# A change to a kernel

A Trainium2 kernel in raw Bass for eight cores. Each change is traced through the code before it is run; then its result is given, and at the end why.

## The inputs

From the reference program:

~~~python
kernel_name = 'mk_seq_preln_d1_jaxref_2048_5c7816'
def setup_inputs(seed: int = 0):
    np.random.seed(seed)
    _w = jnp.asarray
    def _L0_attn_setup():
        import jax, jax.numpy as jnp
        import numpy as np
        B, S, H = (2, 2048, 2048)
        NH, HD = (16, H // 16)
        WINDOW = 1024
        THETA = 10000.0
        EPS = 1e-06
        def rmsnorm(x, w):
            var = jnp.mean(jnp.square(x), axis=-1, keepdims=True)
            return x * jax.lax.rsqrt(var + EPS) * w
        def rope(x, cos, sin):
            d2 = x.shape[-1] // 2
            x1, x2 = (x[..., :d2], x[..., d2:])
            c = cos[None, :, None, :]
            s = sin[None, :, None, :]
            return jnp.concatenate([x1 * c - x2 * s, x2 * c + x1 * s], axis=-1)
        key = jax.random.key(seed)
        k1, k2, k3 = jax.random.split(key, 3)
        sc = 1.0 / np.sqrt(H)
        return {'hidden_states': jax.random.normal(k1, (B, S, H), dtype=jnp.float32), 'Wqkv': jax.random.normal(k2, (H, 3 * H), dtype=jnp.float32) * sc, 'q_norm_w': jnp.ones((H,), dtype=jnp.float32), 'k_norm_w': jnp.ones((H,), dtype=jnp.float32), 'Wo': jax.random.normal(k3, (H, H), dtype=jnp.float32) * sc}
    _L0_attn_in = _L0_attn_setup()
    def _L0_ffn_setup():
        import jax, jax.numpy as jnp
        import numpy as np
        def ternary_quantize(t, threshold, scale):
            return jnp.where(t > threshold, scale, jnp.where(t < -threshold, -scale, 0.0)).astype(t.dtype)
        key = jax.random.key(seed)
        k1, k2, k3 = jax.random.split(key, 3)
        B, S, D = (4, 4096, 2048)
        x = jax.random.normal(k1, (B, S, D), dtype=jnp.float32)
        weight = jax.random.normal(k2, (D, D), dtype=jnp.float32) * 0.02
        rram_variation = jax.random.normal(k3, (D, D), dtype=jnp.float32) * 0.05
        return {'x': x, 'weight': weight, 'rram_variation': rram_variation}
    _L0_ffn_in = _L0_ffn_setup()
    _d = {
        "L0_attn_hidden_states": _L0_attn_in["hidden_states"],
        "L0_attn_Wqkv": _L0_attn_in["Wqkv"],
        "L0_attn_q_norm_w": _L0_attn_in["q_norm_w"],
        "L0_attn_k_norm_w": _L0_attn_in["k_norm_w"],
        "L0_attn_Wo": _L0_attn_in["Wo"],
        "L0_ffn_weight": _L0_ffn_in["weight"],
        "L0_ffn_rram_variation": _L0_ffn_in["rram_variation"],
    }
    _x0 = _d["L0_attn_hidden_states"]
    _d["L0_attn_hidden_states"] = jax.random.normal(jax.random.fold_in(jax.random.key(seed), 1), (1, 8192, 2048), dtype=_x0.dtype)
    del _x0
    return _d
~~~

## The kernel

This version passes the check below. Parts that the changes do not touch are left out, as marked.

~~~python
import numpy as np
import ml_dtypes
import concourse.bass as bass
import concourse.mybir as mybir
from concourse.bass_utils import run_bass_kernel_spmd
F32 = mybir.dt.float32
BF16 = mybir.dt.bfloat16
AF = mybir.ActivationFunctionType
ALU = mybir.AluOpType
bfdt = ml_dtypes.bfloat16
NCORES = 8
S, D = 8192, 2048
NH = 16
NT = 16
NQ = 8
LN_EPS = 1e-5
RMS_EPS = 1e-6
THETA = 10000.0
NEG = -1e30
V0, Q0, K0, V1, V2, V3, END = 0, 16, 48, 112, 128, 144, 160
BLOCKS = ([(8, V0, Q0)] + [(c, Q0 + 8 * c, Q0 + 8 * (c + 1)) for c in range(4)]
          + [(4 + c, K0 + 16 * c, K0 + 16 * (c + 1)) for c in range(4)]
          + [(9, V1, V2), (10, V2, V3), (11, V3, END)])
HEADS = [12, 13, 14, 15, 0, 1, 2, 3, 4, 5, 6, 7, 8, 9, 10, 11]
POS = {h: p for p, h in enumerate(HEADS)}
VLAG = 1
NSTEP = NH * NQ
NPAIR = NSTEP // 2
NFF = 64
NFF_B = 44
NFF_K = 56
FF_LATE = {6: 56, 7: 57, 8: 58, 9: 59, 15: 60, 16: 61, 17: 62, 18: 63}
FF_AT = {}
ROPEQ_AT = {}
# ... lines 35 to 49 left out
def build_nc():
    nc = bass.Bass("TRN2", target_bir_lowering=False)
    x_d = nc.dram_tensor("x_all", [NT * 128, D], F32, kind="ExternalInput").ap()
    wqkv_d = nc.dram_tensor("wqkv", [12, 128, 8192], F32, kind="ExternalInput").ap()
    wo_d = nc.dram_tensor("wo", [4, 128, 8192], F32, kind="ExternalInput").ap()
    wfT_d = nc.dram_tensor("wfT", [4, 128, 8192], F32, kind="ExternalInput").ap()
    rrT_d = nc.dram_tensor("rrT", [4, 128, 8192], F32, kind="ExternalInput").ap()
    qkw_d = nc.dram_tensor("qkw", [128, 2 * NH], F32, kind="ExternalInput").ap()
    cos_d = nc.dram_tensor("cosT", [128, 2048], F32, kind="ExternalInput").ap()
    sin_d = nc.dram_tensor("sinT", [128, 2048], F32, kind="ExternalInput").ap()
    role_d = nc.dram_tensor("role", [1, 1], mybir.dt.int32, kind="ExternalInput").ap()
    mask_d = nc.dram_tensor("mask", [128, 1280], BF16, kind="ExternalInput").ap()
    y_d = nc.dram_tensor("y", [NQ * 128, D], F32, kind="ExternalOutput").ap()
    vhbm = nc.dram_tensor("vhbm", [3, 128, 8192], BF16, kind="Internal").ap()
    qhbm = nc.dram_tensor("qhbm", [NH, 128, 1024], BF16, kind="Internal").ap()
    ffhbm = nc.dram_tensor("ffhbm", [4, 128, 8192], BF16, kind="Internal").ap()
    ident_dram = nc.inline_tensor(np.eye(128, dtype=bfdt), name="ident_c")
    ones_dram = nc.inline_tensor(np.ones((128, 128), dtype=bfdt), name="ones_c")
    bias_np = np.tile(np.array([LN_EPS, RMS_EPS, 128.0 * RMS_EPS], dtype=np.float32)[None, :], (128, 1))
    bias_dram = nc.inline_tensor(bias_np, name="bias_c")
    def sb(name, shape, dtype):
        return nc.alloc_sbuf_tensor(name, shape, dtype).ap()
    RA = sb("RA", [128, 32768], BF16)
    RB = sb("RB", [128, 32768], BF16)
    RC = sb("RC", [128, 16384], BF16)
    RW = sb("RW", [128, 16384], BF16)
    stg = sb("stg", [128, 4096], BF16)
    sq = sb("sq", [128, 1024], F32)
    tmp = sb("tmp", [128, 1024], BF16)
    ident = sb("ident", [128, 128], BF16)
# ... lines 80 to 92 left out
    ps = nc.alloc_psum_tensor("ps", [128, 4096], F32).ap()
    psb = ps.bitcast(BF16)
# ... lines 95 to 97 left out
    RA32, RB32, RC32, RW32 = (r.bitcast(F32) for r in (RA, RB, RC, RW))
    stg32 = stg.bitcast(F32)
    def xslot(t):
        return RB32[:, 2048 * (t % 4):2048 * (t % 4 + 1)]
    def xln(t):
        return RB[:, 16384 + 2048 * (t % 2):16384 + 2048 * (t % 2 + 1)]
    def xlnT(d, tok, n):
        return RA[:, 2048 * d + tok:2048 * d + tok + n]
    def rows(region, width, off, stride, n, m):
        return bass.AP(region.tensor, off, [[width, 128], [stride, n], [1, m]])
    def bank(b):
        return ps[:, 512 * b:512 * (b + 1)]
    def bankb(b, n):
        return psb[:, 1024 * b:1024 * b + n]
    def vbank(g):
        return bank({END - 6: 5, END - 5: 6, END - 4: 5, END - 3: 6, END - 2: 7, END - 1: 7}.get(g, g % 3))
    def wslot(b):
        return RW[:, 8192 * (b % 2):8192 * (b % 2 + 1)]
    def kT(h, tok, n):
        return RB[:, 2048 * h + tok:2048 * h + tok + n]
    def qT(p, tok, n):
        return RC[:, 1024 * p + tok:1024 * p + tok + n]
    def vstg(n):
        return stg[:, 512 * (n % 4):512 * (n % 4 + 1)]
    QACC = [3, 4]
    KACC = [6, 7, 3, 4]
    ONESB = [5, 5, 5, 6, 7, 3]
# ... lines 125 to 128 left out
    k_hl = ([tmp[:, 512 * i:512 * (i + 1)] for i in range(2)] + [sq.bitcast(BF16)[:, 1024 + 512 * i:1536 + 512 * i] for i in range(2)]
# ... lines 130 to 133 left out
    def sqs(n):
        return sq[:, 512 * (n % 2):512 * (n % 2 + 1)]
    def fw(k):
        if k < NFF_B // 2:
            return RB32[:, 12288 + 1024 * (k % 2):12288 + 1024 * (k % 2 + 1)]
        return RC32[:, 4096 + 1024 * (k % 2):4096 + 1024 * (k % 2 + 1)]
    def fr(k):
        if k < NFF_B // 2:
            return RB32[:, 14336 + 1024 * (k % 2):14336 + 1024 * (k % 2 + 1)]
        return RC32[:, 6144 + 1024 * (k % 2):6144 + 1024 * (k % 2 + 1)]
    def fo(u):
        if u >= NFF_K:
            return stg[:, 2048 + 512 * (u % 4):2048 + 512 * (u % 4 + 1)]
        return stg[:, 512 * (u % 8):512 * (u % 8 + 1)]
    mask_first, mask_last, mask_all = RW[:, 0:128], RW[:, 128:256], RW[:, 256:1280]
    def sm(n):
        c = 640 + 1152 * (n % 2)
        return RW32[:, c:c + 1152]
    sqb = sq.bitcast(BF16)
    def place(n, l):
        if n % 2 == 0:
            return 8 if l == 4 else l - (l > 4)
        return 0 if l == 4 else l + (l < 4)
    def prob(n):
        if n % 7 == 2:
            return stg[:, 2560:3712]
        if n % 7 == 3:
            return sqb[:, 0:1152]
        o = (5888, 7040, 0, 0, 10752, 11904, 13056)[n % 7]
        return RW[:, o:o + 1152]
    def pT_place(m):
        return (stg, 4096, 0) if m % 2 == 0 else (RW, 16384, 8192)
    def pT_even(m):
        r, w, o = pT_place(m)
        return rows(r, w, o, 256, 8, 128)
    def pT_odd_words(m):
        r, w, o = pT_place(m)
        return rows(stg32 if w == 4096 else RW32, w // 2, (o + 384) // 2, 128, 8, 64)
    def pT_ninth_words(m):
        r, w, o = pT_place(m)
        return rows(stg32 if w == 4096 else RW32, w // 2, (o + 2048) // 2, 192, 2, 64)
    def pT_in(m, u):
        r, w, o = pT_place(m)
        c0, c1 = (0, 128) if u == 0 else (128, 256) if u == 9 else (0, 256)
        return r[:, o + 256 * u + c0:o + 256 * u + c1]
    VBASE = [0, 8192, 24576]
    def vtile(h, t):
        c, o = h // 4, 128 * (h % 4)
        if c == 3:
            return RC[:, 8192 + 512 * t + o:8192 + 512 * t + o + 128]
        return RA[:, VBASE[c] + 512 * t + o:VBASE[c] + 512 * t + o + 128]
    def scores(n):
        return ps[:, 0:1152] if n % 2 == 0 else ps[:, 1408:2560]
    WOB = [24576, 0, 8192, 16384]
    def x2(j, c0, n):
        return RA32[:, 2048 * j + c0:2048 * j + c0 + n]
    def xq(j):
        return stg[:, 2048 * (j % 2):2048 * (j % 2 + 1)]
    def ffw(c, d):
        if c < 2:
            return RW[:, 8192 * c + 512 * d:8192 * c + 512 * (d + 1)]
        return RB[:, 8192 * (c - 2) + 512 * d:8192 * (c - 2) + 512 * (d + 1)]
    def sem(name):
        return nc.alloc_semaphore(name)
# ... lines 198 to 202 left out
    pj_mm, pj_free = sem("pj_mm"), sem("pj_free")
    v0_spill = [sem(f"v0_spill{i}") for i in range(4)]
    v_spill = [sem(f"v_spill{i}") for i in range(4)]
# ... lines 206 to 218 left out
    q_back = [sem(f"q_back{i}") for i in range(2)]
    v_back = [sem(f"v_back{i}") for i in range(3)]
    s_mm, s_max, p_exp, p_rcp, p_out = (sem(n) for n in ("s_mm", "s_max", "p_exp", "p_rcp", "p_out"))
    even_pe, odd_pe, ninth_pe, even_out, odd_out, ninth_out, pv_mm, o_out = (
        sem(n) for n in ("even_pe", "odd_pe", "ninth_pe", "even_out", "odd_out", "ninth_out", "pv_mm", "o_out"))
    wo_in = [sem(f"wo_in{i}") for i in range(4)]
    xr_in = [sem(f"xr_in{i}") for i in range(8)]
    ff_back = [sem(f"ff_back{i}") for i in range(4)]
    wo_mm, x2_out, l2_bn, l2_aggr, l2_std, l2_thr, l2_gt, xq_out = (
        sem(n) for n in ("wo_mm", "x2_out", "l2_bn", "l2_aggr", "l2_std", "l2_thr", "l2_gt", "xq_out"))
# ... lines 229 to 231 left out
    with nc.Block() as block:
        @block.sync
        def _(e):
            e.dma_start(out=bias[:], in_=bias_dram.ap()).then_inc(c_in[0], 16)
            e.dma_start(out=role[:], in_=role_d).then_inc(c_in[4], 16)
            e.dma_start(out=xslot(0), in_=x_d[0:128, :]).then_inc(x_in[0], 16)
            e.dma_start(out=ident[:], in_=ident_dram.ap()).then_inc(c_in[1], 16)
            e.dma_start(out=xslot(1), in_=x_d[128:256, :]).then_inc(x_in[1], 16)
            e.dma_start(out=ones[:], in_=ones_dram.ap()).then_inc(c_in[2], 16)
            e.wait_ge(w_in[0][2], 16)
# ... lines 242 to 247 left out
            def ff_load(k):
                c, i = divmod(k, 8)
                if k >= 2:
                    e.wait_ge(ff_out, 2 * k - 2)
                e.dma_start(out=fw(k), in_=wfT_d[c][:, 1024 * i:1024 * (i + 1)]).then_inc(fw_in[k % 2], 16)
                e.dma_start(out=fr(k), in_=rrT_d[c][:, 1024 * i:1024 * (i + 1)]).then_inc(fr_in[k % 2], 16)
# ... lines 254 to 257 left out
            for g in range(Q0, V1):
# ... lines 259 to 261 left out
                for u in FF_AT.get(g, []):
# ... lines 263 to 266 left out
                    if u % 4 == 3:
                        q = u // 4
                        e.wait_ge(ff_out, u + 1)
                        e.dma_start(out=ffhbm[q // 4][:, 2048 * (q % 4):2048 * (q % 4 + 1)],
                                    in_=stg[:, 2048 * (q % 2):2048 * (q % 2 + 1)]).then_inc(ff_spill[q % 2], 16)
                if g in ROPEQ_AT:
                    p = ROPEQ_AT[g]
                    if p >= 4:
                        e.wait_ge(q_rope, p + 1)
                        e.dma_start(out=qhbm[p], in_=qT(p, 0, 1024)).then_inc(q_spill[p // 8], 16)
            e.wait_ge(ff_out, NFF_K)
            for g in range(V1, V3):
                c, t = 1 + (g - V1) // 16, g % 16
                if g < V1 + 4:
                    s = slice(512 * t, 512 * (t + 1))
                    e.dma_start(out=k_rawc[:, s], in_=cos_d[:, s]).then_inc(ktab_in[t], 16)
                    e.dma_start(out=k_raws[:, s], in_=sin_d[:, s]).then_inc(ktab_in[t], 16)
                e.wait_ge(pj_free, g + 1)
                e.dma_start(out=vhbm[c][:, 512 * t:512 * (t + 1)], in_=vstg(g)).then_inc(v_spill[g % 4], 16)
            e.wait_ge(pj_mm, V3)
            e.dma_start(out=RW[:, 0:1280], in_=mask_d).then_inc(mask_in, 16)
            e.wait_ge(k_rope, 32)
            e.dma_start(out=rows(RC, 16384, 4096, 1024, 4, 1024),
                        in_=bass.AP(qhbm.tensor, 4 * 131072, [[1024, 128], [131072, 4], [1, 1024]])).then_inc(q_back[0], 16)
            e.wait_ge(pj_mm, END)
            for i in range(4):
                e.wait_ge(v0_spill[i], 16 * 4)
                e.wait_ge(v_spill[i], 16 * 8)
            for c, n in ((0, 4), (1, 18)):
                e.wait_ge(pv_mm, n)
                e.dma_start(out=RA[:, VBASE[c]:VBASE[c] + 8192], in_=vhbm[c]).then_inc(v_back[c], 16)
            e.wait_ge(pv_mm, 32)
            e.dma_start(out=rows(RC, 16384, 8192, 1024, 8, 1024),
                        in_=bass.AP(qhbm.tensor, 8 * 131072, [[1024, 128], [131072, 8], [1, 1024]])).then_inc(q_back[1], 16)
            e.wait_ge(pv_mm, 48)
            e.dma_start(out=RA[:, VBASE[2]:VBASE[2] + 8192], in_=vhbm[2]).then_inc(v_back[2], 16)
            for j in (4, 5):
                e.dma_start(out=x2(j, 0, 2048), in_=x_d[1024 + 128 * j:1152 + 128 * j, :]).then_inc(xr_in[j], 16)
            for c, j0 in ((0, 0), (1, 2), (2, 6)):
                e.wait_ge(pv_mm, 64 + 32 * c)
                for j in (j0, j0 + 1):
                    e.dma_start(out=x2(j, 0, 2048), in_=x_d[1024 + 128 * j:1152 + 128 * j, :]).then_inc(xr_in[j], 16)
            for i in range(2):
                e.wait_ge(ff_spill[i], 16 * 7)
                e.wait_ge(ffl_spill[i], 16)
            e.dma_start(out=RW[:, 0:8192], in_=ffhbm[0]).then_inc(ff_back[0], 16)
            e.dma_start(out=RW[:, 8192:16384], in_=ffhbm[1]).then_inc(ff_back[1], 16)
            for j in range(NQ):
                e.wait_ge(xq_out, j + 1)
                e.dma_start_transpose(out=rows(RC, 16384, 128 * j, 1024, 16, 128), in_=xq(j)).then_inc(xq_T[j % 2], 16)
            e.wait_ge(wo_mm, 32)
            e.dma_start(out=RB[:, 0:8192], in_=ffhbm[2]).then_inc(ff_back[2], 16)
            e.dma_start(out=RB[:, 8192:16384], in_=ffhbm[3]).then_inc(ff_back[3], 16)
            for n in range(32):
                c, j = divmod(n, NQ)
                e.wait_ge(y_res, n + 1)
                e.dma_start(out=y_d[128 * j:128 * (j + 1), 512 * c:512 * (c + 1)],
                            in_=sq[:, 512 * (n % 2):512 * (n % 2 + 1)]).then_inc(y_out[n % 2], 16)
            e.wait_ge(y_out[0], 16 * 16)
            e.wait_ge(y_out[1], 16 * 16)
        @block.gpsimd
        def _(e):
# ... lines 329 to 348 left out
            def ffl_load(k):
                c, i = divmod(k, 8)
                e.dma_start(out=fw(k), in_=wfT_d[c][:, 1024 * i:1024 * (i + 1)]).then_inc(fwl_in[k % 2], 16)
                e.dma_start(out=fr(k), in_=rrT_d[c][:, 1024 * i:1024 * (i + 1)]).then_inc(frl_in[k % 2], 16)
            def ffl_store(q):
                e.wait_ge(ff_out, 4 * q + 4)
                e.dma_start(out=ffhbm[q // 4][:, 2048 * (q % 4):2048 * (q % 4 + 1)],
                            in_=stg[:, 2048:4096]).then_inc(ffl_spill[q % 2], 16)
# ... lines 357 to 364 left out
            def wo_load(c, k):
                e.dma_start(out=RB[:, WOB[c] + 2048 * k:WOB[c] + 2048 * (k + 1)],
                            in_=wo_d[c][:, 2048 * k:2048 * (k + 1)]).then_inc(wo_in[c], 16)
            for n in range(NSTEP):
# ... lines 369 to 371 left out
                if n >= 36 and n % 32 in (4, 8, 12, 16):
                    c = n // 32 - 1
                    e.wait_ge(s_mm, 32 * (c + 1))
                    wo_load(c, n % 32 // 4 - 1)
                if n in (106, 114, 122):
                    k = (n - 106) // 8
                    e.wait_ge(s_mm, 8 * (13 + k))
                    wo_load(3, k)
            e.wait_ge(s_mm, NSTEP)
            wo_load(3, 3)
        @block.tensor
        def _(e):
            e.wait_ge(c_in[1], 16)
            def w_wait(b, k):
                e.wait_ge(w_in[b % 2][k], 16 * (b // 2 + 1))
            def bank_free(g):
                if g >= 3:
                    e.wait_ge(pj_free, g - 2)
            def v_group(b, g, t):
                if g < END - 6:
                    bank_free(g)
                elif g == END - 6:
                    e.wait_ge(rms_std, 6)
                elif g in (END - 4, END - 3):
                    e.wait_ge(pj_free, g - 1)
                elif g == END - 1:
                    e.wait_ge(pj_free, g)
                for d in range(16):
                    if t == 0 and d % 4 == 0:
                        w_wait(b, d // 4)
                    m = e.matmul(vbank(g), xlnT(d, 128 * t, 128), wslot(b)[:, 512 * d:512 * (d + 1)],
                                 start=(d == 0), stop=(d == 15))
                m.then_inc(pj_mm, 1)
            def qk_group(b, g, hh, tok, first):
                bank_free(g)
                for d in range(16):
                    if first and d % 4 == 0:
                        w_wait(b, d // 4)
                    m = e.matmul(bank(g % 3), wslot(b)[:, 512 * d + 128 * hh:512 * d + 128 * (hh + 1)],
                                 xlnT(d, tok, 512), start=(d == 0), stop=(d == 15))
                m.then_inc(pj_mm, 1)
            def sum_rows(n, hl):
                if n == 0:
                    e.wait_ge(c_in[2], 16)
                e.wait_ge(hl_out, 2 * (n + 1))
                if n in (1, 2):
                    e.wait_ge(rms_std, n)
                e.matmul(bank(ONESB[n]), ones[:], hl[0], start=True, stop=False)
                e.matmul(bank(ONESB[n]), ones[:], hl[1], start=False, stop=True).then_inc(ones_mm, 1)
            e.wait_ge(c_in[4], 16)
            has_halo = e.value_load(role[0:1, 0:1])
            def program(halo):
# ... lines 424 to 459 left out
                def q_ap(n):
                    p, j = divmod(n, NQ)
                    return qT(p, 128 * j, 128)
                def s_part(n, base, k0, k1):
                    p, j = divmod(n, NQ)
                    cut = min(max(NQ - j, k0), k1) if not halo else k0
                    masked = [(0, mask_first)] if k0 == 0 and cut == 0 else []
                    if k1 == 9:
                        masked.append((8, mask_last))
                    if cut > k0:
                        m = e.matmul(ps[:, base + 128 * k0:base + 128 * cut], ident[:], mask_all[:, 0:128 * (cut - k0)],
                                     start=True, stop=cut == k1)
                    if cut < k1:
                        m = e.matmul(ps[:, base + 128 * cut:base + 128 * k1], q_ap(n), kT(HEADS[p], 128 * (j + cut), 128 * (k1 - cut)),
                                     start=cut == k0, stop=not masked)
                    for i, (u, mask) in enumerate(masked):
                        m = e.matmul(ps[:, base + 128 * u:base + 128 * (u + 1)], ident[:], mask, start=False, stop=i == len(masked) - 1)
                    return m
                def s_ready(n):
                    p, j = divmod(n, NQ)
                    if j == 0:
                        e.wait_ge(k_rope, 2 * (p + 1))
                    if n == 32:
                        e.wait_ge(q_back[0], 16)
                    if n == 64:
                        e.wait_ge(q_back[1], 16)
                def s_wide(n):
                    if n % 2:
                        s_ready(n)
                    if n % 2 == 0:
                        s_part(n, 0, 0, 4)
                        s_part(n, -128, 5, 9).then_inc(s_mm, 1)
                    else:
                        s_part(n, 1536, 0, 4)
                        s_part(n, 1408, 5, 9)
                def s_last(n):
                    if n % 2 == 0:
                        s_ready(n)
                        s_part(n, 512, 4, 5)
                    else:
                        s_part(n, 896, 4, 5).then_inc(s_mm, 1)
                e.wait_ge(mask_in, 16)
                e.wait_ge(pj_free, END - 6)
                def wo_part(n, p0, p1):
                    j, c = divmod(n, 4)
                    for p in range(p0, p1):
                        h = HEADS[p]
                        m = e.matmul(bank(n % 4), qT(p, 128 * j, 128), RB[:, WOB[c] + 512 * h:WOB[c] + 512 * (h + 1)],
                                     start=(p == 0), stop=(p == NH - 1))
                    if p1 == NH:
                        m.then_inc(wo_mm, 1)
                def pv_part(m):
                    p, j = divmod(2 * m, NQ)
                    e.wait_ge(even_out, m + 1)
                    e.wait_ge(odd_out, m + 1)
                    e.wait_ge(ninth_out, m + 1)
                    if m in (16, 32, 48):
                        e.wait_ge(v_back[m // 16 - 1], 16)
                    if m % 2 == 0 and m >= 2:
                        e.wait_ge(o_out, m // 2)
                    for u in (1, 0, 9, 2, 3, 4, 5, 6, 7, 8):
                        c0, c1 = (0, 128) if u == 0 else (128, 256) if u == 9 else (0, 256)
                        o = 3584 + 256 * (m % 2)
                        mm = e.matmul(ps[:, o + c0:o + c1], vtile(HEADS[p], j + u), pT_in(m, u), start=u == 1, stop=u == 8)
                    mm.then_inc(pv_mm, 2)
                def t_tile(col, n, l):
                    b = 128 * place(n, l)
                    return e.transpose(psb[:, col:col + 128], prob(n)[:, b:b + 128], ident[:])
                def t_even(m):
                    e.wait_ge(p_out, 2 * m + 1)
                    if m == 0:
                        e.wait_ge(pj_free, END - 3)
                    else:
                        e.wait_ge(ninth_out, m)
                    for l in range(8):
                        mm = t_tile(5120 + 128 * l, 2 * m, l)
                    mm.then_inc(even_pe, 1)
                def t_ninth(m):
                    e.wait_ge(p_out, 2 * m + 2)
                    e.wait_ge(even_out, m + 1)
                    t_tile(5120, 2 * m, 8)
                    t_tile(5248, 2 * m + 1, 8).then_inc(ninth_pe, 1)
                def t_odd(m):
                    if m == 0:
                        e.wait_ge(pj_free, END - 2)
                    else:
                        e.wait_ge(odd_out, m)
                    for l in range(8):
                        mm = t_tile(6144 + 128 * l, 2 * m + 1, l)
                    mm.then_inc(odd_pe, 1)
                def attention():
                    s_last(0)
                    s_wide(0)
                    s_wide(1)
                    v_group(11, END - 4, NT - 4)
                    for k in range(NPAIR + 4):
                        i = 2 * k
                        if i < NSTEP:
                            e.wait_ge(s_max, i + 1)
                            if i + 2 < NSTEP:
                                s_last(i + 2)
                            s_last(i + 1)
                            if i + 2 < NSTEP:
                                s_wide(i + 2)
                        if k < 2:
                            v_group(11, END - 3 + 2 * k, NT - 3 + 2 * k)
                        if 0 <= k - 3 < NPAIR:
                            t_ninth(k - 3)
                            t_odd(k - 3)
                        if k >= 4:
                            if k == 4:
                                e.wait_ge(pj_free, END)
                            pv_part(k - 4)
                        if 0 <= k - 2 < NPAIR:
                            t_even(k - 2)
                        if i + 3 < NSTEP:
                            e.wait_ge(s_max, i + 2)
                            s_wide(i + 3)
                        if k == 0:
                            v_group(11, END - 2, NT - 2)
                        if NPAIR <= k < NPAIR + 3:
                            c = k - NPAIR
                            e.wait_ge(s_max, NSTEP)
                            e.wait_ge(wo_in[c], 64)
                            if c == 0:
                                e.wait_ge(o_out, 29)
                            wo_part(c, 0, NH - 1)
                attention()
                for j in range(NQ):
                    if j == 0:
                        e.wait_ge(o_out, 31)
                    if j == 4:
                        e.wait_ge(o_out, 32)
                    for c in range(4):
                        n = 4 * j + c
# ... lines 595 to 618 left out
        def _(e):
            e.wait_ge(c_in[0], 16)
            def v_evac(g):
                e.wait_ge(pj_mm, g + 1)
                if g < Q0 and g >= 4:
                    e.wait_ge(v0_spill[g % 4], 16 * (g // 4))
                if g == V1:
                    e.wait_ge(ff_spill[0], 16 * 7)
                if V1 + 4 <= g < V3:
                    e.wait_ge(v_spill[g % 4], 16 * ((g - V1) // 4))
                dst = vstg(g) if g < V3 else RC[:, 8192 + 512 * (g - V3):8192 + 512 * (g - V3 + 1)]
                e.copy(dst, vbank(g)).then_inc(pj_free, 1)
# ... lines 631 to 647 left out
            def rms_log(n, dst, scale, b):
                e.wait_ge(ones_mm, n + 1)
                e.activation(out=dst, in_=bank(ONESB[n]), func=AF.Ln, scale=scale, bias=b).then_inc(rms_ln, 1)
            def rms_root(n, dst):
                e.wait_ge(rms_ln, n + 1)
                e.activation(out=dst, in_=dst, func=AF.Exp, scale=-0.5).then_inc(rms_std, 1)
# ... lines 654 to 697 left out
            def p_part(i):
                e.wait_ge(s_max, i + 1)
                if i >= 7 and i % 2:
                    e.wait_ge(ninth_pe, (i - 7) // 2 + 1)
                elif i >= 7:
                    e.wait_ge(odd_pe, (i - 7) // 2 + 1)
                if i >= 8:
                    e.wait_ge(p_rcp, i - 7)
                e.activation(out=prob(i), in_=sm(i), func=AF.Exp, scale=-1.0, bias=negm[:, i % 8:i % 8 + 1],
                             accum_out=rowsum[:, i % 8:i % 8 + 1]).then_inc(p_exp, 1)
            e.wait_ge(ffl_spill[1], 16)
            for i in range(4):
                e.wait_ge(v_spill[i], 16 * 8)
            for k in range(NPAIR + 4):
# ... lines 712 to 715 left out
                m = k - 3
                if 0 <= m < NPAIR:
                    e.wait_ge(ninth_pe, m + 1)
                    if m >= 2:
                        e.wait_ge(pv_mm, 2 * m - 2)
                    e.copy(pT_ninth_words(m), ps[:, 2560:2688].rearrange("p (l c) -> p l c", l=2)).then_inc(ninth_out, 1)
                    e.wait_ge(odd_pe, m + 1)
                    e.copy(pT_odd_words(m), ps[:, 3072:3584].rearrange("p (l c) -> p l c", l=8)).then_inc(odd_out, 1)
# ... lines 724 to 727 left out
                if k >= 5 and k % 2:
                    qd = (k - 5) // 2
                    e.wait_ge(pv_mm, 4 * qd + 4)
                    e.copy(qT(qd // 2, 512 * (qd % 2), 512), bank(7)).then_inc(o_out, 1)
            for j in range(NQ):
# ... lines 733 to 736 left out
        def _(e):
            for t in range(NT + 1):
# ... lines 739 to 748 left out
                if t >= 1:
                    e.wait_ge(xt6_pe, t)
                    e.tensor_copy(out=rows(RA, 32768, 128 * (t - 1), 2048, 8, 128), in_=bankb(6, 1024)).then_inc(xt6_out, 1)
                if t < NT:
                    r, m = rs[:, t % 2:t % 2 + 1], mv[:, 2 * (t % 2):2 * (t % 2) + 1]
# ... lines 754 to 759 left out
            def ff_unit(u):
                k, c = u // 2, slice(512 * (u % 2), 512 * (u % 2 + 1))
                late = u >= NFF_K
                t = sq.bitcast(BF16) if late else tmp
                if late:
                    e.wait_ge(fwl_in[k % 2], 16 * ((u - NFF_K) // 4 + 1))
                else:
                    e.wait_ge(fw_in[k % 2], 16 * (k // 2 + 1))
                if u >= 1:
                    e.wait_ge(ff_out, u)
                e.tensor_single_scalar(t[:, 0:512], fw(k)[:, c], 0.2, ALU.is_gt).then_inc(ff_gt, 1)
                e.wait_ge(ff_gt, u + 1)
                e.scalar_tensor_tensor(t[:, 512:1024], fw(k)[:, c], -0.2, t[:, 0:512], ALU.is_lt, ALU.subtract).then_inc(ff_lt, 1)
                if late:
                    e.wait_ge(frl_in[k % 2], 16 * ((u - NFF_K) // 4 + 1))
                else:
                    e.wait_ge(fr_in[k % 2], 16 * (k // 2 + 1))
                e.wait_ge(ff_lt, u + 1)
                if u == 0:
                    for i in range(4):
                        e.wait_ge(v0_spill[i], 16 * 4)
                if u == NFF_K:
                    e.wait_ge(ff_spill[1], 16 * 7)
                elif u == NFF_K + 4:
                    e.wait_ge(ffl_spill[0], 16)
                elif u % 4 == 0 and u >= 8:
                    e.wait_ge(ff_spill[u // 4 % 2], 16 * (u // 8))
                e.scalar_tensor_tensor(fo(u), fr(k)[:, c], 1.0 / 0.6, t[:, 512:1024], ALU.mult, ALU.subtract).then_inc(ff_out, 1)
            def split(n, acc, hl):
                e.tensor_copy(out=hl[0], in_=bank(acc)).then_inc(hl_out, 1)
                e.wait_ge(hl_out, 2 * n + 1)
                e.tensor_sub(hl[1], bank(acc), hl[0]).then_inc(hl_out, 1)
            def tables(n, r, rawc, raws, cosr, sinr):
                e.wait_ge(rms_std, n + 1)
                e.tensor_mul(cosr, rawc, r).then_inc(tab, 1)
                e.tensor_mul(sinr, raws, r).then_inc(tab, 1)
            def rope(k, z, cosr, sinr, done):
                e.tensor_mul(tmp[64:128, :], z[0:64, :], sinr[0:64, :]).then_inc(rope_t, 1)
                e.tensor_mul(tmp[0:64, :], z[64:128, :], sinr[64:128, :]).then_inc(rope_t, 1)
                e.wait_ge(rope_t, 2 * k + 2)
                e.tensor_mul(z, z, cosr).then_inc(rope_m, 1)
                e.wait_ge(rope_m, k + 1)
                e.tensor_add(z, z, tmp[:]).then_inc(done, 1)
# ... lines 803 to 837 left out
            def k_table(n):
                c = slice(512 * n, 512 * (n + 1))
                e.wait_ge(ktab_in[n], 32)
                tables(2 + n, k_root[n], k_rawc[:, c], k_raws[:, c], k_cos[:, c], k_sin[:, c])
# ... lines 842 to 851 left out
            for k in range(32):
# ... lines 853 to 860 left out
                if k in FF_LATE:
                    ff_unit(FF_LATE[k])
            def s_part(i):
                e.wait_ge(s_mm, i + 1)
                if i >= 2:
                    e.wait_ge(p_exp, i - 1)
                e.tensor_scalar(out=sm(i), in0=scores(i), scalar1=-1.0, scalar2=None, op0=ALU.mult, op1=ALU.min,
                                accum_out=negm[:, i % 8:i % 8 + 1]).then_inc(s_max, 1)
            for i in range(4):
                e.wait_ge(v_spill[i], 16 * 8)
            for k in range(NPAIR + 3):
                if k < NPAIR:
                    s_part(2 * k)
                m = k - 3
                if m >= 0:
                    e.wait_ge(even_pe, m + 1)
                    if m >= 2:
                        e.wait_ge(pv_mm, 2 * m - 2)
                    e.tensor_copy(out=pT_even(m), in_=bankb(5, 1024).rearrange("p (l c) -> p l c", l=8)).then_inc(even_out, 1)
# ... lines 880 to 882 left out
                if 0 <= n < NSTEP:
                    e.wait_ge(p_exp, n + 2)
                    if n >= 8:
                        e.wait_ge(p_out, n - 6)
                    e.reciprocal(rinv[:, n % 8:n % 8 + 2], rowsum[:, n % 8:n % 8 + 2]).then_inc(p_rcp, 2)
            for j in range(NQ):
                b0 = 24 * (j % 2)
                e.wait_ge(xr_in[j], 16)
                for c in range(4):
                    n = 4 * j + c
                    e.wait_ge(wo_mm, n + 1)
                    e.tensor_add(x2(j, 512 * c, 512), bank(n % 4), x2(j, 512 * c, 512)).then_inc(x2_out, 1)
                    e.wait_ge(x2_out, n + 1)
                    e.bn_stats(out=bnst[:, b0 + 6 * c:b0 + 6 * (c + 1)], in_=x2(j, 512 * c, 512)).then_inc(l2_bn, 1)
                mn, va = mv[:, 2 * (j % 2):2 * (j % 2) + 1], std[:, j % 2:j % 2 + 1]
                th, tl = thr[:, 2 * (j % 2):2 * (j % 2) + 1], thr[:, 2 * (j % 2) + 1:2 * (j % 2) + 2]
# ... lines 899 to 921 left out
_NC_CACHE = {}
def kernel(L0_attn_hidden_states, L0_attn_Wqkv, L0_attn_q_norm_w, L0_attn_k_norm_w,
           L0_attn_Wo, L0_ffn_weight, L0_ffn_rram_variation):
    X = np.ascontiguousarray(np.asarray(L0_attn_hidden_states, dtype=np.float32)
                             .reshape(S, D))
    def blocks(w):
        n = w.shape[1] // 512
        return np.ascontiguousarray(w.reshape(16, 128, n, 512).transpose(2, 1, 0, 3).reshape(n, 128, 8192))
# ... lines 930 to 970 left out
~~~

## The check

Each version is built for the chip and then run in the instruction-level simulator with its race detector on. The run must end, and the outputs must be finite and agree with the reference within bounds. A version can fail by a data race, a semaphore race, a deadlock, NaN or inf, wrong values, a read of memory that it has not written, or a refusal by the build. The simulator fills memory that was never written with NaN and refuses most reads of bytes that still belong to an earlier tile.

## Change 1, to the kernel above

~~~diff
--- before.py
+++ after.py
@@ -73,9 +73,7 @@
     RB = sb("RB", [128, 32768], BF16)
     RC = sb("RC", [128, 16384], BF16)
     RW = sb("RW", [128, 16384], BF16)
-    stg = sb("stg", [128, 4096], BF16)
-    sq = sb("sq", [128, 1024], F32)
-    tmp = sb("tmp", [128, 1024], BF16)
+    ST = sb("ST", [128, 7168], BF16)
     ident = sb("ident", [128, 128], BF16)
     ones = sb("ones", [128, 128], BF16)
     qkw = sb("qkw_s", [128, 2 * NH], F32)
@@ -96,7 +94,9 @@
     nc.const_aps.register(F32, RMS_EPS, bias[:, 1:2])
     nc.const_aps.register(F32, 128.0 * RMS_EPS, bias[:, 2:3])
     RA32, RB32, RC32, RW32 = (r.bitcast(F32) for r in (RA, RB, RC, RW))
-    stg32 = stg.bitcast(F32)
+    ST32 = ST.bitcast(F32)
+    stg, sqb, tmp = ST[:, 0:4096], ST[:, 4096:6144], ST[:, 6144:7168]
+    stg32, sq = ST32[:, 0:2048], ST32[:, 2048:3072]
     def xslot(t):
         return RB32[:, 2048 * (t % 4):2048 * (t % 4 + 1)]
     def xln(t):
@@ -110,7 +110,7 @@
     def bankb(b, n):
         return psb[:, 1024 * b:1024 * b + n]
     def vbank(g):
-        return bank({END - 6: 5, END - 5: 6, END - 4: 5, END - 3: 6, END - 2: 7, END - 1: 7}.get(g, g % 3))
+        return bank(6 + g % 2 if g >= END - 6 else g % 3)
     def wslot(b):
         return RW[:, 8192 * (b % 2):8192 * (b % 2 + 1)]
     def kT(h, tok, n):
@@ -126,7 +126,7 @@
     q_root = [RB32[:, 8192 + 512 * i:8192 + 512 * (i + 1)] for i in range(2)]
     q_rawc, q_raws = RB32[:, 9216:10240], RB32[:, 10240:11264]
     q_cos, q_sin = RB[:, 22528:23552], RB[:, 23552:24576]
-    k_hl = ([tmp[:, 512 * i:512 * (i + 1)] for i in range(2)] + [sq.bitcast(BF16)[:, 1024 + 512 * i:1536 + 512 * i] for i in range(2)]
+    k_hl = ([tmp[:, 512 * i:512 * (i + 1)] for i in range(2)] + [sqb[:, 1024 + 512 * i:1536 + 512 * i] for i in range(2)]
             + [RC[:, c:c + 512] for c in (5120, 7168, 5632, 7680)])
     k_root = [sq[:, 0:512], sq[:, 512:1024], stg32[:, 1024:1536], stg32[:, 1536:2048]]
     k_rawc, k_raws = RC32[:, 4096:6144], RC32[:, 6144:8192]
@@ -149,33 +149,27 @@
     def sm(n):
         c = 640 + 1152 * (n % 2)
         return RW32[:, c:c + 1152]
-    sqb = sq.bitcast(BF16)
-    def place(n, l):
-        if n % 2 == 0:
-            return 8 if l == 4 else l - (l > 4)
-        return 0 if l == 4 else l + (l < 4)
+    def prob2(m):
+        r, o = ((ST, 0), (RW, 5888), (ST, 2304), (RW, 8192))[m % 4]
+        return r[:, o:o + 2304]
     def prob(n):
-        if n % 7 == 2:
-            return stg[:, 2560:3712]
-        if n % 7 == 3:
-            return sqb[:, 0:1152]
-        o = (5888, 7040, 0, 0, 10752, 11904, 13056)[n % 7]
-        return RW[:, o:o + 1152]
+        o = 1152 * (n % 2)
+        return prob2(n // 2)[:, o:o + 1152]
     def pT_place(m):
-        return (stg, 4096, 0) if m % 2 == 0 else (RW, 16384, 8192)
-    def pT_even(m):
+        return ((RW, 16384, 10496), (RW, 16384, 12800), (ST, 7168, 4608))[m % 3]
+    def pT_tiles(m):
         r, w, o = pT_place(m)
-        return rows(r, w, o, 256, 8, 128)
-    def pT_odd_words(m):
-        r, w, o = pT_place(m)
-        return rows(stg32 if w == 4096 else RW32, w // 2, (o + 384) // 2, 128, 8, 64)
-    def pT_ninth_words(m):
-        r, w, o = pT_place(m)
-        return rows(stg32 if w == 4096 else RW32, w // 2, (o + 2048) // 2, 192, 2, 64)
+        return rows(r, w, o, 128, 18, 128)
     def pT_in(m, u):
         r, w, o = pT_place(m)
-        c0, c1 = (0, 128) if u == 0 else (128, 256) if u == 9 else (0, 256)
-        return r[:, o + 256 * u + c0:o + 256 * u + c1]
+        if u == 0:
+            return rows(r, w, o, 128, 1, 128)
+        if u == 9:
+            return rows(r, w, o + 2176, 128, 1, 128)
+        return rows(r, w, o + 128 * u, 1024, 2, 128)
+    def o_cols(m, c0, c1):
+        o = 3072 + 512 * (m // 2 % 2) + 256 * (m % 2)
+        return ps[:, o + c0:o + c1].rearrange("p (a c) -> p a c", c=128)
     VBASE = [0, 8192, 24576]
     def vtile(h, t):
         c, o = h // 4, 128 * (h % 4)
@@ -183,7 +177,7 @@
             return RC[:, 8192 + 512 * t + o:8192 + 512 * t + o + 128]
         return RA[:, VBASE[c] + 512 * t + o:VBASE[c] + 512 * t + o + 128]
     def scores(n):
-        return ps[:, 0:1152] if n % 2 == 0 else ps[:, 1408:2560]
+        return ps[:, 1536 * (n % 2):1536 * (n % 2) + 1152]
     WOB = [24576, 0, 8192, 16384]
     def x2(j, c0, n):
         return RA32[:, 2048 * j + c0:2048 * j + c0 + n]
@@ -219,8 +213,8 @@
     q_back = [sem(f"q_back{i}") for i in range(2)]
     v_back = [sem(f"v_back{i}") for i in range(3)]
     s_mm, s_max, p_exp, p_rcp, p_out = (sem(n) for n in ("s_mm", "s_max", "p_exp", "p_rcp", "p_out"))
-    even_pe, odd_pe, ninth_pe, even_out, odd_out, ninth_out, pv_mm, o_out = (
-        sem(n) for n in ("even_pe", "odd_pe", "ninth_pe", "even_out", "odd_out", "ninth_out", "pv_mm", "o_out"))
+    t_in = [sem(f"t_in{i}") for i in range(3)]
+    pv_mm, o_out = sem("pv_mm"), sem("o_out")
     wo_in = [sem(f"wo_in{i}") for i in range(4)]
     xr_in = [sem(f"xr_in{i}") for i in range(8)]
     ff_back = [sem(f"ff_back{i}") for i in range(4)]
@@ -288,24 +282,12 @@
             e.wait_ge(k_rope, 32)
             e.dma_start(out=rows(RC, 16384, 4096, 1024, 4, 1024),
                         in_=bass.AP(qhbm.tensor, 4 * 131072, [[1024, 128], [131072, 4], [1, 1024]])).then_inc(q_back[0], 16)
-            e.wait_ge(pj_mm, END)
-            for i in range(4):
-                e.wait_ge(v0_spill[i], 16 * 4)
-                e.wait_ge(v_spill[i], 16 * 8)
-            for c, n in ((0, 4), (1, 18)):
-                e.wait_ge(pv_mm, n)
-                e.dma_start(out=RA[:, VBASE[c]:VBASE[c] + 8192], in_=vhbm[c]).then_inc(v_back[c], 16)
-            e.wait_ge(pv_mm, 32)
-            e.dma_start(out=rows(RC, 16384, 8192, 1024, 8, 1024),
-                        in_=bass.AP(qhbm.tensor, 8 * 131072, [[1024, 128], [131072, 8], [1, 1024]])).then_inc(q_back[1], 16)
-            e.wait_ge(pv_mm, 48)
-            e.dma_start(out=RA[:, VBASE[2]:VBASE[2] + 8192], in_=vhbm[2]).then_inc(v_back[2], 16)
-            for j in (4, 5):
-                e.dma_start(out=x2(j, 0, 2048), in_=x_d[1024 + 128 * j:1152 + 128 * j, :]).then_inc(xr_in[j], 16)
-            for c, j0 in ((0, 0), (1, 2), (2, 6)):
-                e.wait_ge(pv_mm, 64 + 32 * c)
-                for j in (j0, j0 + 1):
-                    e.dma_start(out=x2(j, 0, 2048), in_=x_d[1024 + 128 * j:1152 + 128 * j, :]).then_inc(xr_in[j], 16)
+            for m in range(NPAIR):
+                e.wait_ge(p_out, 2 * m + 2)
+                if m >= 3:
+                    e.wait_ge(pv_mm, 2 * m - 4)
+                e.dma_start_transpose(out=pT_tiles(m), in_=prob2(m)).then_inc(t_in[m % 3], 16)
+            e.wait_ge(pv_mm, NSTEP)
             for i in range(2):
                 e.wait_ge(ff_spill[i], 16 * 7)
                 e.wait_ge(ffl_spill[i], 16)
@@ -392,10 +374,8 @@
                     bank_free(g)
                 elif g == END - 6:
                     e.wait_ge(rms_std, 6)
-                elif g in (END - 4, END - 3):
+                elif g >= END - 4:
                     e.wait_ge(pj_free, g - 1)
-                elif g == END - 1:
-                    e.wait_ge(pj_free, g)
                 for d in range(16):
                     if t == 0 and d % 4 == 0:
                         w_wait(b, d // 4)
@@ -483,21 +463,11 @@
                         e.wait_ge(q_back[0], 16)
                     if n == 64:
                         e.wait_ge(q_back[1], 16)
-                def s_wide(n):
-                    if n % 2:
-                        s_ready(n)
-                    if n % 2 == 0:
-                        s_part(n, 0, 0, 4)
-                        s_part(n, -128, 5, 9).then_inc(s_mm, 1)
-                    else:
-                        s_part(n, 1536, 0, 4)
-                        s_part(n, 1408, 5, 9)
-                def s_last(n):
-                    if n % 2 == 0:
-                        s_ready(n)
-                        s_part(n, 512, 4, 5)
-                    else:
-                        s_part(n, 896, 4, 5).then_inc(s_mm, 1)
+                def s_step(n):
+                    s_ready(n)
+                    for k0, k1 in ((0, 4), (4, 8), (8, 9)):
+                        m = s_part(n, 1536 * (n % 2), k0, k1)
+                    m.then_inc(s_mm, 1)
                 e.wait_ge(mask_in, 16)
                 e.wait_ge(pj_free, END - 6)
                 def wo_part(n, p0, p1):
@@ -510,71 +480,33 @@
                         m.then_inc(wo_mm, 1)
                 def pv_part(m):
                     p, j = divmod(2 * m, NQ)
-                    e.wait_ge(even_out, m + 1)
-                    e.wait_ge(odd_out, m + 1)
-                    e.wait_ge(ninth_out, m + 1)
+                    e.wait_ge(t_in[m % 3], 16 * (m // 3 + 1))
                     if m in (16, 32, 48):
                         e.wait_ge(v_back[m // 16 - 1], 16)
-                    if m % 2 == 0 and m >= 2:
-                        e.wait_ge(o_out, m // 2)
+                    if m % 2 == 0 and m >= 4:
+                        e.wait_ge(o_out, m // 2 - 1)
                     for u in (1, 0, 9, 2, 3, 4, 5, 6, 7, 8):
                         c0, c1 = (0, 128) if u == 0 else (128, 256) if u == 9 else (0, 256)
-                        o = 3584 + 256 * (m % 2)
-                        mm = e.matmul(ps[:, o + c0:o + c1], vtile(HEADS[p], j + u), pT_in(m, u), start=u == 1, stop=u == 8)
+                        mm = e.matmul(o_cols(m, c0, c1), vtile(HEADS[p], j + u), pT_in(m, u), start=u == 1, stop=u == 8)
                     mm.then_inc(pv_mm, 2)
-                def t_tile(col, n, l):
-                    b = 128 * place(n, l)
-                    return e.transpose(psb[:, col:col + 128], prob(n)[:, b:b + 128], ident[:])
-                def t_even(m):
-                    e.wait_ge(p_out, 2 * m + 1)
-                    if m == 0:
-                        e.wait_ge(pj_free, END - 3)
-                    else:
-                        e.wait_ge(ninth_out, m)
-                    for l in range(8):
-                        mm = t_tile(5120 + 128 * l, 2 * m, l)
-                    mm.then_inc(even_pe, 1)
-                def t_ninth(m):
-                    e.wait_ge(p_out, 2 * m + 2)
-                    e.wait_ge(even_out, m + 1)
-                    t_tile(5120, 2 * m, 8)
-                    t_tile(5248, 2 * m + 1, 8).then_inc(ninth_pe, 1)
-                def t_odd(m):
-                    if m == 0:
-                        e.wait_ge(pj_free, END - 2)
-                    else:
-                        e.wait_ge(odd_out, m)
-                    for l in range(8):
-                        mm = t_tile(6144 + 128 * l, 2 * m + 1, l)
-                    mm.then_inc(odd_pe, 1)
                 def attention():
-                    s_last(0)
-                    s_wide(0)
-                    s_wide(1)
+                    s_step(0)
+                    s_step(1)
                     v_group(11, END - 4, NT - 4)
                     for k in range(NPAIR + 4):
                         i = 2 * k
-                        if i < NSTEP:
+                        if i + 2 < NSTEP:
                             e.wait_ge(s_max, i + 1)
-                            if i + 2 < NSTEP:
-                                s_last(i + 2)
-                            s_last(i + 1)
-                            if i + 2 < NSTEP:
-                                s_wide(i + 2)
+                            s_step(i + 2)
                         if k < 2:
                             v_group(11, END - 3 + 2 * k, NT - 3 + 2 * k)
-                        if 0 <= k - 3 < NPAIR:
-                            t_ninth(k - 3)
-                            t_odd(k - 3)
                         if k >= 4:
                             if k == 4:
                                 e.wait_ge(pj_free, END)
                             pv_part(k - 4)
-                        if 0 <= k - 2 < NPAIR:
-                            t_even(k - 2)
                         if i + 3 < NSTEP:
                             e.wait_ge(s_max, i + 2)
-                            s_wide(i + 3)
+                            s_step(i + 3)
                         if k == 0:
                             v_group(11, END - 2, NT - 2)
                         if NPAIR <= k < NPAIR + 3:
@@ -697,30 +629,36 @@
                         rms_root(n, k_root[n - 2])
             def p_part(i):
                 e.wait_ge(s_max, i + 1)
-                if i >= 7 and i % 2:
-                    e.wait_ge(ninth_pe, (i - 7) // 2 + 1)
-                elif i >= 7:
-                    e.wait_ge(odd_pe, (i - 7) // 2 + 1)
+                if i >= 8 and i % 2 == 0:
+                    m = i // 2 - 4
+                    e.wait_ge(t_in[m % 3], 16 * (m // 3 + 1))
                 if i >= 8:
                     e.wait_ge(p_rcp, i - 7)
                 e.activation(out=prob(i), in_=sm(i), func=AF.Exp, scale=-1.0, bias=negm[:, i % 8:i % 8 + 1],
                              accum_out=rowsum[:, i % 8:i % 8 + 1]).then_inc(p_exp, 1)
+            def x_back(j):
+                e.dma_start(out=x2(j, 0, 2048), in_=x_d[1024 + 128 * j:1152 + 128 * j, :]).then_inc(xr_in[j], 16)
             e.wait_ge(ffl_spill[1], 16)
             for i in range(4):
+                e.wait_ge(v0_spill[i], 16 * 4)
                 e.wait_ge(v_spill[i], 16 * 8)
             for k in range(NPAIR + 4):
                 if k < NPAIR:
                     p_part(2 * k)
                 if k < 2:
                     v_evac(END - 4 + 2 * k)
-                m = k - 3
-                if 0 <= m < NPAIR:
-                    e.wait_ge(ninth_pe, m + 1)
-                    if m >= 2:
-                        e.wait_ge(pv_mm, 2 * m - 2)
-                    e.copy(pT_ninth_words(m), ps[:, 2560:2688].rearrange("p (l c) -> p l c", l=2)).then_inc(ninth_out, 1)
-                    e.wait_ge(odd_pe, m + 1)
-                    e.copy(pT_odd_words(m), ps[:, 3072:3584].rearrange("p (l c) -> p l c", l=8)).then_inc(odd_out, 1)
+                for c, at in ((0, 2), (1, 8), (2, 16)):
+                    if k == at:
+                        e.dma_start(out=RA[:, VBASE[c]:VBASE[c] + 8192], in_=vhbm[c]).then_inc(v_back[c], 16)
+                if k == 22:
+                    e.wait_ge(pv_mm, 32)
+                    e.dma_start(out=rows(RC, 16384, 8192, 1024, 8, 1024),
+                                in_=bass.AP(qhbm.tensor, 8 * 131072, [[1024, 128], [131072, 8], [1, 1024]])).then_inc(q_back[1], 16)
+                for j0, at, n in ((4, 26, 0), (0, 38, 64), (2, 54, 96)):
+                    if at <= k < at + 2:
+                        if n:
+                            e.wait_ge(pv_mm, n)
+                        x_back(j0 + k - at)
                 if k < NPAIR:
                     p_part(2 * k + 1)
                 if k < 2:
@@ -728,7 +666,10 @@
                 if k >= 5 and k % 2:
                     qd = (k - 5) // 2
                     e.wait_ge(pv_mm, 4 * qd + 4)
-                    e.copy(qT(qd // 2, 512 * (qd % 2), 512), bank(7)).then_inc(o_out, 1)
+                    e.copy(qT(qd // 2, 512 * (qd % 2), 512), bank(6 + qd % 2)).then_inc(o_out, 1)
+            e.wait_ge(pv_mm, NSTEP)
+            x_back(6)
+            x_back(7)
             for j in range(NQ):
                 e.wait_ge(l2_aggr, j + 1)
                 e.activation(out=std[:, j % 2:j % 2 + 1], in_=mv[:, 2 * (j % 2) + 1:2 * (j % 2) + 2], func=AF.Sqrt,
@@ -760,7 +701,7 @@
             def ff_unit(u):
                 k, c = u // 2, slice(512 * (u % 2), 512 * (u % 2 + 1))
                 late = u >= NFF_K
-                t = sq.bitcast(BF16) if late else tmp
+                t = sqb if late else tmp
                 if late:
                     e.wait_ge(fwl_in[k % 2], 16 * ((u - NFF_K) // 4 + 1))
                 else:
@@ -871,12 +812,6 @@
             for k in range(NPAIR + 3):
                 if k < NPAIR:
                     s_part(2 * k)
-                m = k - 3
-                if m >= 0:
-                    e.wait_ge(even_pe, m + 1)
-                    if m >= 2:
-                        e.wait_ge(pv_mm, 2 * m - 2)
-                    e.tensor_copy(out=pT_even(m), in_=bankb(5, 1024).rearrange("p (l c) -> p l c", l=8)).then_inc(even_out, 1)
                 if k < NPAIR:
                     s_part(2 * k + 1)
                 n = 2 * k - 2
~~~

### Trace

1. The diff, hunk by hunk.
 - `stg`, `sq` and `tmp` become slices of one `ST` [128, 7168] BF16: stg 0:4096, sqb 4096:6144, tmp 6144:7168.
 - `vbank`: groups 154..159 go to banks 6/7 alternately. `v_group` waits change for g >= 156.
 - `place` goes. `prob2` gets four slots: ST 0, RW 5888, ST 2304, RW 8192. `pT_place` gets three: RW 10496, RW 12800, ST 4608.
 - `scores`: banks 0-2 for even n, 3-5 for odd n. `o_cols`: banks 6/7.
 - The even/odd/ninth semaphores give way to `t_in[3]`.
 - SP: loses `wait_ge(pj_mm, END)`, the spill waits and the v_back, q_back[1] and x2 loads; gains 64 `dma_start_transpose`.
 - PE: transposes removed, `s_step` added. ACT: gains the loads, loses the copies. DVE: loses the pT copy.

2. `ST` layout. prob2(0) is 0:2304, prob2(2) is 2304:4608 and pT slot 2 is 4608:6912, all disjoint within 7168. Slot 2 lies on sqb 512:2048 and tmp 0:768. Their last projection-phase users are DVE rope, `k_table` and late `ff_unit` work, ACT's `rms_root`, and `sum_rows` on PE. The DVE loop over 32 ropes precedes `s_part(0)`, and `p_out` follows from `s_max`. The stg bytes are covered by ACT's waits on `ffl_spill[1]` and `v_spill`. No new total is formed: 4096+2048+1024 is the old sum.

3. Score layout. `s_step(n)` writes (0,4), (4,8), (8,9) at base 1536*(n%2): columns 0:512, 512:1024, 1024:1152, one bank each. With cut = 8 in the part (8,9), `cut > k0` is false, so the matmul has start=True. A partly masked part has its identity matmul start the bank and its second matmul go with start=False on disjoint columns, where the bits are clear. Natural block order makes `place` unnecessary.

4. Are the banks free at the start? Banks 0-2: `wait_ge(pj_free, END - 6)` gives groups through 153 evacuated. Banks 3-5: `wait_ge(rms_std, 6)` before group 154 puts every ones-sum read behind PE. Group 156 needs pj_free 155, so bank 6 (group 154) is empty; 157 needs 156 (bank 7); 158 needs 157; 159 needs 158. `pv_part(0)` waits for pj_free END, which closes banks 6/7.

5. Output banks. For m = 4 (q = 2, bank 6), `wait_ge(o_out, 1)` means q = 0 was copied. ACT copies `bank(6 + qd % 2)` after pv_mm 4qd+4. For m = 62, o_out 30 covers q = 29, which used bank 7 like q = 31. Consistent.

6. Transpose content. The destination is 18 blocks of 128. `pT_in(m, u)` for 1..8 takes blocks u and u+8; block u+8 is l = u-1 of the odd step, matching V tile j+u. u = 0 takes block 0 and u = 9 takes block 17 (offset 2176). Byte offsets 20992, 25600 and 9216 are multiples of 32, and BF16 into SBUF from SP is legal by the Trainium skill's DMA page. All transposes are on SP and ACT's new DMAs are plain copies, so its warning on two transposing streams does not apply.

7. Semaphore reuse. t_in[0] serves m = 0, 3, 6. Transpose 3 waits for pv_mm 2, which `pv_part(0)` raises after waiting t_in[0] >= 16. So two transposes never fill one count together, and the pT slot is free. `p_part(8)` waits t_in[0] >= 16, releasing prob2(0); `p_part(i)` odd follows it on ACT.

8. Moved ACT loads. v_back[0] at k = 2 overwrites xlnT in RA. `v_evac(159)` at ACT k = 1 waited for pj_mm 160, so all projection reads are done, and v0_spill/v_spill are waited before the loop. q_back[1] waits for pv_mm 32, the last use of V chunk 3. x_back(0) waits 64, x_back(2) waits 96, and x_back(6) waits NSTEP; j = 4, 5 use RA 16384:24576, which holds no V. These close.

9. Removed waits on SP. Old SP had `e.wait_ge(pj_mm, END)`. Does anything now hold transpose 0 behind the last projection groups? Its destination is RW 10496:12800. `wslot(11)` is RW 8192:16384, and `v_group(11, ...)` reads `wslot(b)[:, 512*d:...]`; d = 4..9 touch 10240:13312. So block 11's weights are live until group 159 finishes.

10. Chain to transpose 0. SP's last waits are pj_mm V3 (144), k_rope 32 and p_out 2.
 - p_out 2 follows the first `p_rcp` (DVE k = 1, n = 0), which waits for p_exp 2.
 - DVE has by then done `s_part(3)`, needing s_mm 4 from `s_step(3)`.
 - PE order is: s_step 0, 1, group 156; at k = 0 s_step(2), group 157, s_step(3), then `v_group(11, END - 2, ...)`; at k = 1 s_step(4), then group 159.
 - ACT's p_exp 2 is preceded by `v_evac(156)` only, needing pj_mm 157.
 So p_out 2 proves group 157 at most. Groups 158 and 159 read RW 10240:13312 with nothing ordering them against the transpose's write.

11. Could the left-out lines close it? Gpsimd lines just before its loop and its three lines inside are unseen; no printed line gives them a pj_mm END wait. Transpose 1 waits p_out 4, via DVE k = 2, `s_part(5)` and `s_step(5)`, which follows group 159 on PE. prob2(3) at RW 8192 is first written by `p_part(6)`, after `v_evac(159)`. The hole is therefore transpose 0 alone, on its first trip.

12. Deadlock check. ACT at k needs transpose k-4, which needs pv(k-7), issued at PE iteration k-3, and p_out 2k-6 from DVE iteration k-3. All point backwards; there is no cycle.

13. Forecast. The one fault found is the unordered write of transpose 0 over block 11's live weights, left by the removal of SP's pj_mm END wait. The ordering is missing on every schedule, whatever the timing, so the race detector should report it. Wrong V rows for the last two token tiles would be the effect if the write lands early. A data race is expected.

Verdict before the run: it fails with a data race (chance of passing: 7 in 100).

### Result

The version failed with a data race.

~~~text
RaceCondition: Single-core race (core 0)
WRITE(RW) without proper synchronization with prior op READ(RW) which is PE instruction #2840, but this WRITE is only synchronized with PE instructions through #2815. The current op is SDMA packets on HWDGE queue of SP (qSPDynamicHW) engines 0,1,2,3,4,5,6,7,8,9,10,11,12,13,14,15 (#147 on engine 0).
Prior Instruction I-4129 :  PE Matmult out=[dt.float32@ps_set+3584:[[4096, 128], [1, 512]]] in=[dt.bfloat16@RW_set+10240:[[16384, 128], [1, 512]], dt.bfloat16@RA_set+10112:[[32768, 128], [1, 128]]] start_tensor_calc=False stop_tensor_calc=False tile_size=(128, 128) tile_position=(0, 0) 
Current Instruction I-297 :  SP DmaTransposeAnt out=[dt.bfloat16@RW_set+10496:[[16384, 128], [128, 18], [1, 128]]] in=[dt.bfloat16@ST_set:[[7168, 128], [1, 2304]]] tile_src_rows=16 tile_src_cols=128  update:S[t_in0]+=16
~~~

## Trying a fix

Steps 9 to 11 found this fault. The message's `RW_set+10240` read into `ps_set+3584` is block 11's d = 4 matmul in bank 7, a late `v_group(11, ...)`; the write is transpose 0 to `RW_set+10496`. SP again needs `wait_ge(pj_mm, END)` ahead of the transposes.

~~~diff
--- before.py
+++ after.py
@@ -283,4 +283,5 @@
             e.dma_start(out=rows(RC, 16384, 4096, 1024, 4, 1024),
                         in_=bass.AP(qhbm.tensor, 4 * 131072, [[1024, 128], [131072, 4], [1, 1024]])).then_inc(q_back[0], 16)
+            e.wait_ge(pj_mm, END)
             for m in range(NPAIR):
                 e.wait_ge(p_out, 2 * m + 2)
~~~

Group 159 raises `pj_mm` to 160 after its last matmul, so every read of `wslot(11)` and `xlnT` precedes transpose 0. No new cycle arises: group 159 needs `s_max` 3 and `pj_free` 158, while ACT first waits on a transpose in `p_part(8)`. Space and counts stay the same. The remaining risk is a second fault behind the first, in the moved loads or the new `t_in` hand-over; the printed waits appear to order both. Chance of passing: 85 in 100.

The patched version passed the check.

The race is gone, and the run raised no second fault in the moved loads or in `t_in`; the patched version was not run on a chip. The wait cures the fault with a real order of SP behind group 159. It gives up any overlap of transpose 0 with groups 158 and 159. Issuing both groups before `s_step(3)` might also serve, but that leans on the unprinted producer of `p_out`, and no run tested it.

## Why change 1 failed

A semaphore wait proves only what its chain reached in each engine's issue order, and the Trainium skill's big-picture page calls unsynced concurrent access to the same memory a real hazard. Before the change, odd pairs' tiles already went to RW 8192, but by ACT and DVE copies that followed PE transposes issued after group 159. SP's removed wait guarded its loads into RA. On a chip, overwritten weights could spoil V (not run).

The trace in hindsight. The forecast was right. Step 10 decided it: p_out 2 "proves group 157 at most", and the run reported a matmul of group 159.

The clash is narrower than steps 9 and 10 suggest with "RW 10240:13312": the write ends at 12800, where d = 9 begins, so only the reads of d = 4 to 8, RW 10240:12800, meet it.

In step 1, "`v_group` waits change for g >= 156" is wrong: 156 and 157 keep their wait for pj_free g - 1, and only 158 and 159 change.

The producer of p_out is not printed, so the link from p_rcp to p_out in step 10 is inferred, and so is the place of `v_evac(159)` in step 8. The reported race agrees with the first. The pass of the patched version supports, in the simulator, the layouts, bank reuse and moved loads of steps 2 to 8.

To carry over. When a write is placed on a region that earlier instructions of another engine may still use, trace the wait of each trip, the first included, back through each engine's issue order to the last such instruction, above all where a removed block carried the wait for it.
